# A change to a kernel

A Trainium2 kernel in Tile for eight cores. Each change is traced through the code before it is run; then its result is given, and at the end why.

## The kernel

This version passes the check below.

~~~python
import math
import concourse.bass as bass
from concourse import mybir
C8 = ("core_a", "core_b", "hbm")
BF = mybir.dt.bfloat16
F16 = mybir.dt.float16
F32 = mybir.dt.float32
ALU = mybir.AluOpType
ACTF = mybir.ActivationFunctionType
AX = mybir.AxisListType.X
E = 192
H = 12
NEXP = 16
V = 50257
NW = 9408
G8 = [list(range(8))]
EPS1, EPS2 = 1e-5, 1e-6
def input_shard_spec():
    return {
        "x": (C8, None, None, None),
        "txt": (C8, None, None),
        "L0_attn_W_o": (None, C8),
        "L0_attn_wte": (None, C8),
        "L0_ffn_wi": (C8, None, None),
        "L0_ffn_wo": (C8, None, None),
    }
def kernel(tc, ins, outs):
    nc = tc.nc
    out = outs[0]
    V_, A_, P_, T_, S_ = nc.vector, nc.scalar, nc.gpsimd, nc.tensor, nc.sync
    with tc.sbuf_pool(name="sb", bufs=1) as sb, tc.psum_pool(name="pw_", bufs=3) as pw_, tc.psum_pool(name="ps_", bufs=3) as ps_, tc.psum_pool(name="pa_", bufs=2) as pa_:
        ms = tc.manual_schedule()
        ms.__enter__()
        def st(shape, dt, name):
            return sb.tile(shape, dt, name=name)
        def ps(shape, dt, name, tag="w"):
            return {"w": pw_, "s": ps_, "a": pa_}[tag].tile(shape, dt, name=name, tag=tag)
        wsrc = st([128, 480], BF, "wsrc")
        def warm(n, tag="s"):
            junk = ps([128, 480], F32, "junk", tag)
            for i in range(n):
                T_.matmul(junk[:], ones[:], wsrc[:], start=True, stop=True)
        xs = st([48, 6, 96], BF, "xs")
        H_b = st([128, E], BF, "hb")
        rows = st([13, E], BF, "rows")
        rows_f = st([1, E], BF, "rows_f")
        pw = st([96, 2, 768], BF, "pw")
        wo_n = st([96, 2, 288], BF, "wo_n")
        pos = st([36, E], BF, "pos")
        pb = st([1, E], BF, "pb")
        rt = st([96, 2, NEXP], BF, "rt")
        lnf_row = st([128, E], BF, "lnf_row")
        def xload(q, c):
            q.dma_start(out=xs[16 * c : 16 * c + 16], in_=ins["x"][0, c].rearrange("(h q) w -> q h w", q=16))
        wte = ins["L0_attn_wte"][:].rearrange("r c -> (r c)")
        wt = st([128, NW], BF, "wt")
        wtv = wte[0 : 128 * NW].rearrange("(p f) -> p f", p=128)
        NWC = [0, 2400, 4800, 7200, NW]
        def wload(i):
            return S_.dma_start(out=wt[:, NWC[i] : NWC[i + 1]], in_=wtv[:, NWC[i] : NWC[i + 1]])
        xload(S_, 0)
        xload(A_, 1)
        xload(S_, 2)
        P_.dma_start(out=rows[0:12, :], in_=ins["L0_attn_W_qk"][:, :])
        A_.dma_start(out=pw[:], in_=ins["L0_tok_proj_w"][:].rearrange("(j p) d -> p j d", p=96))
        S_.dma_start(out=H_b[:], in_=ins["txt"][0])
        A_.preload_act_table_set("natural_log_exp_and_others")
        P_.dma_start(out=rows[12:13, :], in_=ins["L0_attn_ln_w"][:].unsqueeze(0))
        S_.dma_start(out=wo_n[:], in_=ins["L0_attn_W_o"][:].rearrange("(j p) d -> p j d", p=96))
        S_.dma_start(out=pos[:], in_=ins["L0_tok_pos_embed"][0])
        S_.dma_start(out=pb[:], in_=ins["L0_tok_proj_b"][:].unsqueeze(0))
        wload(0)
        wload(1)
        ones = st([128, 128], BF, "ones")
        V_.memset(ones[:], 1.0)
        V_.memset(wsrc[:], 0.0)
        warm(7)
        ident = st([128, 128], BF, "ident")
        P_.affine_select(ident[:], ones[:], pattern=[[-1, 128]], compare_op=ALU.is_equal, fill=0.0, base=0, channel_multiplier=1)
        epsc = st([128, 3], F32, "epsc")
        for i, v in enumerate((1e-10 / (1 + EPS1), 1e-5, 1e-11 / (1 + EPS2))):
            V_.memset(epsc[:, i : i + 1], v)
        zeros = st([128, 128], BF, "zeros")
        V_.memset(zeros[:], 0.0)
        mask = st([128, 128], BF, "mask")
        P_.affine_select(mask[:], zeros[:], pattern=[[-1, 128]], compare_op=ALU.is_ge, fill=-1e30, base=0, channel_multiplier=1)
        nreg = st([128, 2], F32, "nreg")
        P_.iota(nreg[:], pattern=[[36, 2]], base=1, channel_multiplier=1, allow_small_or_imprecise_dtypes=True)
        V_.reciprocal(nreg[:], nreg[:])
        vA = st([96, 2, 128], BF, "vA")
        P_.memset(vA[:], 0.0)
        PB = st([128, 6, 384], BF, "PB")
        P_.memset(PB[:, :, 164:220], 0.0)
        PAn = st([36, 6, 128], BF, "PAn")
        P_.memset(PAn[:], 0.0)
        for c in (164, 219):
            P_.memset(PB[:, :, c : c + 1], 1.0)
        for c in (36, 91):
            P_.memset(PAn[:, :, c : c + 1], 1.0)
        P_.dma_start(out=rows_f[:], in_=ins["L0_ffn_ln_w"][:].unsqueeze(0))
        P_.dma_start(out=rt[:], in_=ins["L0_ffn_w_router"][:].rearrange("(k p) e -> p k e", p=96))
        P_.dma_start(out=lnf_row[:], in_=ins["L0_ffn_ln_w"][:].partition_broadcast(128))
        cols = st([96, 2, 13], F32, "cols")
        w2 = st([96, 2, H], F32, "w2")
        lnAs = st([96, 2], F32, "lnAs")
        def small_rows(part):
            if part == 0:
                rps = small_rows.t = ps([96, 2, 14], BF, "rps")
                for k in range(2):
                    T_.transpose(rps[:, k, 0:13], rows[:, k * 96 : k * 96 + 96], ident[0:13, 0:13])
                return
            V_.tensor_copy(cols[:], small_rows.t[:, :, 0:13])
            V_.tensor_mul(w2[:], cols[:, :, 0:H], cols[:, :, 12:13].to_broadcast([96, 2, H]))
            A_.activation(w2[:], w2[:], ACTF.Square, scale=float((1.0 / math.sqrt(E)) ** 0.5 * (1 + EPS1) ** -0.5))
            V_.tensor_scalar(lnAs[:], cols[:, :, 12], float((1 + EPS1) ** -0.5), None, ALU.mult)
        xhT = st([96, 2, 164], BF, "xhT")
        vT = st([96, 2, 128], BF, "vT")
        qw = st([96, 2, H, 164], BF, "qw")
        def stats(src, n, dst, name):
            s6 = st([128, 6], F32, "s6" + name)
            V_.bn_stats(s6[0:n], src)
            V_.bn_aggr(dst, s6[0:n])
        ln = {}
        def ln_stats(c, n, src):
            mv = st([128, 2], F32, f"mv{c}")
            stats(src, n, mv[0:n], f"a{c}")
            rs = st([128, 1], F32, f"rs{c}")
            A_.activation(rs[0:n], mv[0:n, 1:2], ACTF.Ln, bias=epsc[0:n, 0:1])
            A_.activation(rs[0:n], rs[0:n], ACTF.Exp, scale=-0.5)
            ln[c] = (mv, rs)
        def ln_norm(c, n, src):
            mv, rs = ln[c]
            xh = ln[c] = st([128, E], BF, f"xh{c}")
            V_.tensor_scalar(xh[0:n], src, mv[0:n, 0:1], rs[0:n], ALU.subtract, ALU.mult)
        def ln_trans(c, n):
            xh = ln[c]
            xtp = ps([96, 2, 128], BF, "xtp")
            for k in range(2):
                T_.transpose(xtp[:, k, 0:n], xh[0:n, k * 96 : k * 96 + 96], ident[0:n, 0:n])
            ln[c] = xtp
        def ln_evac(c, n):
            lo, hi = (36, 164) if c else (0, 36)
            V_.tensor_copy(xhT[:, :, lo:hi], ln[c][:, :, 0:n])
        def make_vT(c, n):
            for k in range(2):
                A_.mul(vT[:, k, :] if c else vA[:, k, 0:36], ln[c][:, k, 0:n], lnAs[:, k : k + 1])
            if c == 0:
                P_.tensor_copy(vA[:, :, 92:128], vA[:, :, 0:36])
        def make_qw(lo, hi, hs, eng=V_):
            nh = hs.stop - hs.start
            eng.tensor_tensor(
                qw[:, :, hs, lo:hi],
                xhT[:, :, lo:hi].unsqueeze(2).to_broadcast([96, 2, nh, hi - lo]),
                w2[:, :, hs].unsqueeze(3).to_broadcast([96, 2, nh, hi - lo]),
                ALU.mult,
            )
        fsel = st([128, 3, 24, 6], BF, "fsel")
        P_.memset(fsel[:], 1.0)
        P_.affine_select(fsel[:], fsel[:], pattern=[[8, 3], [-1, 24], [-24, 6]], compare_op=ALU.is_equal, fill=0.0, base=0, channel_multiplier=1)
        nego = st([128, 128], BF, "nego")
        P_.memset(nego[:], -(2.0**-16))
        xp = st([48, 576], BF, "xp")
        xpv = xp[:].rearrange("p (w h v) -> p w h v", w=16, h=6)
        V_.tensor_copy(xpv[:], xs[:].rearrange("p h (v w) -> p w h v", w=16))
        small_rows(0)
        xT = st([96, 2, 4, 36], BF, "xT")
        for hf in range(2):
            xps = ps([96, 4, 3, 12], F32, "xps")
            for th in range(3):
                T_.matmul(xps[:, :, th, :].rearrange("p f c -> p c f"), xp[:, th * 192 + hf * 96 : th * 192 + hf * 96 + 96], ident[0:48, 0:48], start=True, stop=True)
            (V_.tensor_copy if hf else A_.copy)(
                xT[:, hf].rearrange("p d (c r) -> p d c r", r=3),
                xps[:].rearrange("p f t c -> p (f t) c").rearrange("p (r d) c -> p d c r", d=4),
            )
        projT = st([96, 8, E], BF, "projT")
        pjs = []
        def projtrans(g):
            pt = ps([96, 4, E], BF, "pt", "s")
            for c in range(4):
                for j in range(2):
                    T_.transpose(pt[:, c, j * 96 : j * 96 + 96], pw[:, j, (4 * g + c) * 96 : (4 * g + c + 1) * 96], ident[0:96, 0:96])
            pjs.append(pt)
        warm(2)
        projtrans(0)
        ln_stats(1, 128, H_b[:])
        small_rows(1)
        A_.copy(projT[:, 0:4, :], pjs[0][:])
        projtrans(1)
        warm(2)
        ln_norm(1, 128, H_b[:])
        ln_trans(1, 128)
        V_.tensor_copy(projT[:, 4:8, :], pjs[1][:])
        wop = ps([96, 3, E], BF, "wop")
        for m in range(3):
            for j in range(2):
                T_.transpose(wop[:, m, j * 96 : j * 96 + 96], wo_n[:, j, m * 96 : m * 96 + 96], ident[0:96, 0:96])
        hA = ps([36, E], F32, "hA", "a")
        for db in range(4):
            for hf in range(2):
                T_.matmul(hA[:], xT[:, hf, db, :], projT[:, db * 2 + hf, :], start=(db == 0 and hf == 0), stop=False)
        T_.matmul(hA[:], ident[0:36, 0:36], pos[:], start=False, stop=False)
        T_.matmul(hA[:], ones[0:1, 0:36], pb[:], start=False, stop=True)
        wol = st([96, 3 * E], BF, "wol")
        A_.copy(wol[:], wop[:].rearrange("p m d -> p (m d)"))
        ln_evac(1, 128)
        make_qw(36, 164, slice(0, 3))
        A_.copy(wt[0:1, NWC[2] : NWC[2] + 1], wol[0:1, 0:1])
        ln_stats(0, 36, hA[:])
        make_vT(1, 128)
        woT = st([96, 8, 3 * E], BF, "woT")
        with tc.collective(replica_groups=G8, shared_outs=[woT[:]], sems=1) as cc:
            (recv,) = cc.sems
            inc = cc.remote_dma_broadcast_einops(woT[:], wol[:], remote_sem=recv, repeat="R p f -> S p R f")
            cc.wait_inc(recv, inc, acquire=[woT[:]])
        for i in range(2, 4):
            wload(i)
        wt2 = st([81, 24], BF, "wt2")
        S_.dma_start(out=wt2[:], in_=wte[128 * NW : V * 24].rearrange("(p f) -> p f", p=81))
        wi = st([96, 2, 2, 768], BF, "wi")
        S_.dma_start(out=wi[:], in_=ins["L0_ffn_wi"][:].rearrange("e (k p) f -> p e k f", p=96))
        wo = st([128, 2, 6, E], BF, "wo")
        S_.dma_start(out=wo[:], in_=ins["L0_ffn_wo"][:].rearrange("e (p f) d -> p e f d", p=128))
        woh = woT[:].rearrange("p r f -> p (r f)").rearrange("p (h k d) -> p h k d", h=H, k=2)
        for g in range(1, 4):
            make_qw(36, 164, slice(3 * g, 3 * g + 3), P_)
        ln_norm(0, 36, hA[:])
        Hh = st([128, E], F32, "Hh")
        A_.copy(Hh[0:36, :], hA[:])
        nm = st([128, H], F32, "nm")
        lB = st([128, H], F32, "lB")
        rB = st([128, H], F32, "rB")
        sBs = {}
        def seg(h):
            return PB[:, h // 2, 220:384] if h % 2 else PB[:, h // 2, 0:164]
        def parts(g):
            for i0, n in ((0, 2), (1, 1)):
                odd = (3 * g + i0) % 2
                yield slice(i0, i0 + 2 * n - 1, 2), slice(3 * g + i0, 3 * g + i0 + 2 * n - 1, 2), (36 if odd else 0), (0 if odd else 128), n
        def scoresB(g):
            sB = sBs[g] = ps([128, 3, 164], F32, "sB", "s")
            for si, sh, tx, im, n in parts(g):
                o = sB[:, si, tx : tx + 128]
                T_.matmul(o, ident[:], mask[:].unsqueeze(1).to_broadcast([128, n, 128]), start=True, stop=False)
                for k in range(2):
                    T_.matmul(o, xhT[:, k, 36:164], qw[:, k, sh, 36:164], start=False, stop=(k == 1))
        def scoresBA(g):
            for si, sh, tx, im, n in parts(g):
                for k in range(2):
                    T_.matmul(sBs[g][:, si, im : im + 36], xhT[:, k, 36:164], qw[:, k, sh, 0:36], start=(k == 0), stop=(k == 1))
        def maxB(g):
            hs = slice(3 * g, 3 * g + 3)
            V_.tensor_reduce(nm[:, hs], sBs[g][:], axis=AX, op=ALU.max, negate=True)
        def expB(g):
            for i in range(3):
                h = 3 * g + i
                A_.activation(seg(h), sBs[g][:, i, :], ACTF.Exp, bias=nm[:, h : h + 1], accum_out=lB[:, h : h + 1])
        def normB(g):
            hs = slice(3 * g, 3 * g + 3)
            V_.reciprocal(rB[:, hs], lB[:, hs])
            for i in range(3):
                h = 3 * g + i
                (P_ if i == 2 and g < 3 else V_).tensor_scalar(seg(h), seg(h), rB[:, h : h + 1], None, ALU.mult)
        PA = st([36, 6, 2, 36], BF, "PA")
        mA = st([36, H], F32, "mA")
        tA = st([36, H, 36], F32, "tA")
        lA = st([36, 6, 2], F32, "lA")
        sA_ = []
        def scoresA():
            sA = ps([36, H, 36], F32, "sA")
            sA_.append(sA)
            T_.matmul(sA[:], ident[0:36, 0:36], mask[0:36, 0:36].unsqueeze(1).to_broadcast([36, H, 36]), start=True, stop=False)
            for k in range(2):
                T_.matmul(sA[:], xhT[:, k, 0:36], qw[:, k, :, 0:36], start=False, stop=(k == 1))
        def softA0():
            V_.tensor_reduce(mA[:], sA_[0][:], axis=AX, op=ALU.max)
            V_.tensor_tensor(tA[:], sA_[0][:], mA[:].unsqueeze(2).to_broadcast([36, H, 36]), ALU.subtract)
            A_.activation(PA[:].rearrange("p a b c -> p (a b) c"), tA[:], ACTF.Exp)
        def softA1():
            V_.tensor_reduce(lA[:], PA[:], axis=AX, op=ALU.add)
            V_.reciprocal(lA[:], lA[:])
            for j in range(2):
                P_.tensor_tensor(PAn[:, :, 92 * j : 92 * j + 36], PA[:, :, j, :], lA[:, :, j : j + 1].to_broadcast([36, 6, 36]), ALU.mult)
        UA = st([128, 6, E], BF, "UA")
        UB = st([128, H, E], BF, "UB")
        ups = {}
        def makeUB(g):
            up = ups[g] = ps([128, 2, E], F32, "up")
            for k in range(2):
                T_.matmul(up[:], vT[:, k, :], woh[:, 2 * g : 2 * g + 2, k, :], start=(k == 0), stop=(k == 1))
        def evUB(g, act):
            (A_.copy if act else V_.tensor_copy)(UB[:, 2 * g : 2 * g + 2, :], ups[g][:])
        def makeUA(g):
            up = ps([128, 2, E], F32, "upA")
            for j in range(2):
                for k in range(2):
                    T_.matmul(up[64 * j : 64 * j + 64], vA[:, k, 64 * j : 64 * j + 64], woh[:, 4 * g + j : 4 * g + j + 3 : 2, k, :], start=(k == 0), stop=(k == 1))
            (V_.tensor_copy if g == 1 else A_.copy)(UA[:, 2 * g : 2 * g + 2, :], up[:])
        wsum = ps([128, 24 * 20], F32, "wsum", "a")
        wsi = [0]
        def wte_row(n):
            for i in range(wsi[0], wsi[0] + n):
                T_.matmul(wsum[0:1], nego[:, 0:1], wt[:, 480 * i : 480 * i + 480], start=(i == 0), stop=False)
            wsi[0] += n
        wacc = ps([128, 3], F32, "wacc", "a")
        NCH = 36
        def wte_sum(i0, i1):
            for i in range(i0, i1):
                a = 4800 + i * 128
                T_.matmul(wacc[:, i % 3 : i % 3 + 1], wt[:, a : a + 128], ones[:, 0:1], start=(i == 0), stop=(i == NCH - 1))
        PTA = st([128, 6, 164], BF, "PTA")
        PTB = st([128, H, 128], BF, "PTB")
        def transB(g, act):
            pt = ps([128, 3, 128], BF, "ptb", "s")
            for i in range(3):
                h = 3 * g + i
                T_.transpose(pt[:, i, :], seg(h)[:, 36:164] if h % 2 else seg(h)[:, 0:128], ident[:])
            (A_.copy if act else V_.tensor_copy)(PTB[:, 3 * g : 3 * g + 3, :], pt[:])
        def transBA(p0, p1, act):
            pt = ps([128, 3, 128], BF, "ptba", "s")
            for p in range(p0, p1):
                T_.transpose(pt[:, p - p0, :], PB[:, p, 128:256], ident[:])
            (A_.copy if act else V_.tensor_copy)(PTA[:, p0:p1, 36:164], pt[:, 0 : p1 - p0, :])
        def transA(act):
            pt = ps([128, 6, 36], BF, "pta", "s")
            for p in range(6):
                T_.transpose(pt[:, p, :], PAn[:, p, :], ident[0:36, 0:36])
            (A_.copy if act else V_.tensor_copy)(PTA[:, :, 0:36], pt[:])
        aB = ps([128, E], F32, "aB", "a")
        acc = {1: aB}
        def attend(g):
            for h in range(3 * g, 3 * g + 3):
                T_.matmul(aB[:], PTB[:, h, :], UB[:, h, :], start=(h == 0), stop=False)
        def attendA(c):
            lo, hi = (36, 164) if c else (0, 36)
            if c == 0:
                acc[0] = ps([36, E], F32, "aA", "a")
            for p in range(6):
                T_.matmul(acc[c][:], PTA[:, p, lo:hi], UA[:, p, :], start=(c == 0 and p == 0), stop=(p == 5))
        wte_row(2)
        scoresB(0)
        ln_trans(0, 36)
        ln_evac(0, 36)
        make_vT(0, 36)
        wte_row(2)
        make_qw(0, 36, slice(0, 3))
        scoresBA(0)
        scoresB(1)
        maxB(0)
        lfp = ps([96, 2], F32, "lfp")
        for k in range(2):
            T_.matmul(lfp[:, k : k + 1], rows_f[:, k * 96 : k * 96 + 96], ones[0:1, 0:1], start=True, stop=True)
        lnF_ = st([96, 2], F32, "lnF")
        A_.copy(lnF_[:], lfp[:])
        rts = st([96, 2, NEXP], BF, "rts")
        for k in range(2):
            A_.mul(rts[:, k, :], rt[:, k, :], lnF_[:, k : k + 1])
        lnFs = st([96, 2], F32, "lnFs")
        A_.mul(lnFs[:], lnF_[:], float((1 + EPS2) ** -0.5))
        make_qw(0, 36, slice(3, 6))
        wte_row(1)
        scoresBA(1)
        expB(0)
        make_qw(0, 36, slice(6, 12))
        maxB(1)
        expB(1)
        wte_row(1)
        scoresB(2)
        scoresBA(2)
        maxB(2)
        expB(2)
        scoresA()
        softA0()
        wte_row(1)
        scoresB(3)
        scoresBA(3)
        wte_row(1)
        iota = st([128, 512], F16, "iota")
        P_.iota(iota[:], pattern=[[1, 512]], base=0, channel_multiplier=0, allow_small_or_imprecise_dtypes=True)
        tab = st([1, 8, 2], F16, "tab")
        P_.iota(tab[:], pattern=[[32, 8], [256, 2]], base=-1, channel_multiplier=0, allow_small_or_imprecise_dtypes=True)
        thr = st([128, 2, 2, 8, 2], F32, "thr")
        P_.iota(thr[:], pattern=[[32, 2], [0, 2], [32, 8], [256, 2]], base=32, channel_multiplier=0, allow_small_or_imprecise_dtypes=True)
        thr = thr[:].rearrange("p i c a b -> p i c (a b)")
        onesh = st([1, 128], F16, "onesh")
        P_.memset(onesh[:], 1.0)
        identh = st([128, 128], F16, "identh")
        P_.tensor_copy(identh[:], ident[:])
        jrow = st([1, 128], F16, "jrow")
        P_.iota(jrow[:].rearrange("o (a b) -> o a b", a=8), pattern=[[32, 8], [1, 16]], base=0, channel_multiplier=0, allow_small_or_imprecise_dtypes=True)
        iR = st([128, 4], F32, "iR")
        P_.iota(iR[:].rearrange("p (a b) -> p a b", a=2), pattern=[[256, 2], [16, 2]], base=0, channel_multiplier=0, allow_small_or_imprecise_dtypes=True)
        normB(0)
        maxB(3)
        expB(3)
        makeUB(0)
        makeUB(1)
        wte_row(1)
        makeUB(2)
        normB(1)
        transB(0, False)
        transBA(0, 1, False)
        wte_row(1)
        wte_sum(0, NCH)
        evUB(0, False)
        evUB(1, True)
        evUB(2, True)
        normB(2)
        transB(1, False)
        transBA(1, 3, False)
        wsm = st([128, 3], BF, "wsm")
        V_.tensor_scalar(wsm[:], wacc[:], -(2.0**-16), None, ALU.mult)
        wsv = wsum[0:1].rearrange("o (r c) -> o c r", c=24)
        for j in range(3):
            T_.matmul(wsv[:, :, 0:6], wsm[:, j : j + 1], fsel[:, j], start=False, stop=False)
        T_.matmul(wsv[:, :, 0], nego[0:81, 0:1], wt2[:], start=False, stop=True)
        avb = st([1, 24], BF, "avb")
        with nc.allow_low_precision("rounded once, as the gathered mean is"):
            V_.tensor_reduce(avb[:], wsv, axis=AX, op=ALU.add)
        avg = st([1, 8, 24], BF, "avg")
        with tc.collective(replica_groups=G8, shared_outs=[avg[:]], sems=1) as cc:
            (recv,) = cc.sems
            inc = cc.remote_dma_broadcast_einops(avg[:], avb[:], remote_sem=recv, repeat="R p f -> S p R f")
            cc.wait_inc(recv, inc, acquire=[avg[:]])
        makeUB(3)
        evUB(3, True)
        attend(0)
        normB(3)
        makeUB(4)
        evUB(4, True)
        transB(2, False)
        transBA(3, 4, True)
        attend(1)
        makeUB(5)
        evUB(5, True)
        transB(3, False)
        softA1()
        transBA(4, 6, True)
        attend(2)
        attend(3)
        tri = st([128, 128], BF, "tri")
        P_.affine_select(tri[:], ones[:], pattern=[[1, 128]], compare_op=ALU.is_ge, fill=0.0, base=0, channel_multiplier=-1)
        sel = st([128, 2, 2, 82], BF, "sel")
        P_.memset(sel[:], 1.0)
        for c, off in ((0, 0), (1, 36)):
            P_.affine_select(sel[:, c], sel[:, c], pattern=[[-1, 2], [-2, 82]], compare_op=ALU.is_equal, fill=0.0, base=off, channel_multiplier=1)
        mv = st([128, 2, 2], F32, "mvb")
        P_.memset(mv[:], 1.0)
        hc = st([128, 2, E], BF, "hc")
        P_.memset(hc[:, 0, :], 0.0)
        P_.tensor_scalar(lnf_row[:], lnf_row[:], float((1 + EPS2) ** -0.5), None, ALU.mult)
        avp = ps([96, 2], F32, "avp")
        for k in range(2):
            T_.matmul(avp[:, k : k + 1], avg[0:1].rearrange("p r f -> p (r f)")[:, k * 96 : k * 96 + 96], ones[0:1, 0:1], start=True, stop=True)
        V_.tensor_scalar(vA[:, :, 36], avp[:], 65536.0 / V, None, ALU.mult)
        V_.tensor_copy(vA[:, :, 91], vA[:, :, 36])
        transA(False)
        makeUA(0)
        makeUA(1)
        makeUA(2)
        attendA(0)
        attendA(1)
        h2 = st([128, 2, E], F32, "h2")
        warm(6)
        cs = ((0, 36, Hh[0:36, :]), (1, 128, H_b[:]))
        s6 = st([128, 2, 6], F32, "s6")
        for c, n, src in cs:
            V_.scalar_tensor_tensor(h2[0:n, c, :], acc[c][:], nreg[0:n, c : c + 1], src, ALU.mult, ALU.add)
            V_.bn_stats(s6[0:n, c, :], h2[0:n, c, :])
        for c, n, _ in cs:
            V_.bn_aggr(mv[0:n, c, :], s6[0:n, c, :])
        for c, n, _ in cs:
            V_.tensor_scalar(hc[0:n, c, :], h2[0:n, c, :], mv[0:n, c, 0:1], None, ALU.subtract)
        rr = st([128, 2, 2], F32, "rr")
        nzT = st([96, 2, 256], BF, "nzT")
        for k in range(2):
            nzp = ps([96, 256], BF, "nzp")
            for c in (1, 0):
                T_.transpose(nzp[:, c * 128 : c * 128 + 128], hc[:, c, k * 96 : k * 96 + 96], ident[:])
            (V_.tensor_copy, A_.copy)[k](nzT[:, k, :], nzp[:])
        warm(1)
        for i in range(2):
            A_.activation(rr[:, i, :], mv[:, :, 1], ACTF.Ln, bias=epsc[:, i + 1 : i + 2])
        A_.activation(rr[:], rr[:], ACTF.Exp, scale=-0.5)
        lg = ps([128, 2, NEXP], F32, "lg")
        for c in range(2):
            for k in range(2):
                T_.matmul(lg[:, c, :], nzT[:, k, c * 128 : c * 128 + 128], rts[:, k, :], start=(k == 0), stop=(k == 1))
        warm(1)
        mx = st([128, 2], F32, "mx")
        V_.tensor_reduce(mx[:], lg[:], axis=AX, op=ALU.max)
        mxb = mx[:].unsqueeze(2).to_broadcast([128, 2, NEXP])
        oh = st([128, 2, NEXP], BF, "oh")
        V_.tensor_tensor(oh[:], lg[:], mxb, ALU.is_equal)
        ls = st([128, 2, NEXP], F32, "ls")
        V_.tensor_tensor(ls[:], lg[:], mxb, ALU.subtract)
        p = st([128, 2], F32, "p")
        for c in range(2):
            A_.activation(ls[:, c, :], ls[:, c, :], ACTF.Exp, scale=rr[:, 1, c : c + 1], accum_out=p[:, c : c + 1])
        prp = ps([128, 2, NEXP], F32, "prp")
        tabr = tab[:].rearrange("o a b -> o (a b)")
        T_.matmul(prp[:], onesh[:], tabr.unsqueeze(1).to_broadcast([1, 2, NEXP]), start=True, stop=False)
        T_.matmul(prp[:, 0, :], tri[0:36, :], oh[0:36, 0, :], start=False, stop=False)
        T_.matmul(prp[:, 1, :], ones[0:36, :], oh[0:36, 0, :], start=False, stop=False)
        T_.matmul(prp[:, 1, :], tri[:], oh[:, 1, :], start=False, stop=True)
        warm(6)
        g_ = st([128, 2, NEXP], F32, "g_")
        V_.tensor_tensor(g_[:], prp[:], thr[:, 0], ALU.is_ge)
        V_.scalar_tensor_tensor(g_[:], g_[:], 4096.0, prp[:], ALU.mult, ALU.add)
        V_.reciprocal(p[:], p[:])
        V_.tensor_tensor(g_[:], g_[:], oh[:], ALU.mult)
        sc = st([128, 2], F32, "sc")
        V_.tensor_mul(sc[:], p[:], rr[:, 1, :])
        slot = st([128, 2], F32, "slot")
        V_.tensor_reduce(slot[:], g_[:], axis=AX, op=ALU.add)
        FX = 130
        fl = st([128, 2], BF, "fl")
        def dispatch(slot, tg, flag=None):
            D = [st([36, 512], BF, "DA" + tg), st([128, 512], BF, "DB" + tg)]
            xd = st([96, 8, FX], BF, "xd" + tg)
            xr = st([96, 8, FX], BF, "xr" + tg)
            for c, n in ((1, 128), (0, 36)):
                V_.tensor_scalar(D[c][:], iota[0:n], slot[0:n, c : c + 1], sc[0:n, c : c + 1], ALU.is_equal, ALU.mult)
            if flag is not None:
                V_.tensor_scalar(fl[:], slot[:], 2048.0, None, ALU.is_gt)
            if flag is None:
                V_.memset(xd[:, :, 128:130], 0.0)
            xdv = xd[:, :, 0:128].rearrange("p r (e k c) -> p k e r c", e=2, k=2)
            xdp = ps([96, 2, 8, 32], F32, "xdp" + tg, "s")
            for c, n in ((1, 128), (0, 36)):
                T_.matmul(xdp[:], hc[0:n, c, 0:96], D[c][:], start=(c == 1), stop=(c == 0))
            V_.tensor_scalar(xdv[:, 0], xdp[:], lnFs[:, 0:1], None, ALU.mult)
            if flag is not None:
                flag(xd)
            xdq = [ps([96, 8, 32], F32, "xdq" + tg, "w") for e in range(2)]
            for e in range(2):
                for c, n in ((1, 128), (0, 36)):
                    T_.matmul(xdq[e][:], hc[0:n, c, 96:192], D[c][:, e * 256 : e * 256 + 256], start=(c == 1), stop=(c == 0))
            A_.mul(xdv[:, 1, 0], xdq[0][:], lnFs[:, 1:2])
            V_.tensor_scalar(xdv[:, 1, 1], xdq[1][:], lnFs[:, 1:2], None, ALU.mult)
            with tc.collective(replica_groups=G8, shared_outs=[xr[:]], sems=1) as cc:
                (recv,) = cc.sems
                inc = cc.remote_dma_broadcast_einops(xr[:], xd[:], remote_sem=recv, rearrange="R p S f -> S p R f")
                cc.wait_inc(recv, inc, acquire=[xr[:]])
            return xr
        def combine_mat(slot, tg):
            slh = st([128, 2], F16, "slh" + tg)
            V_.tensor_copy(slh[:], slot[:])
            slp = ps([128, 164], F32, "slp" + tg)
            for c, n, lo, hi in ((0, 36, 0, 36), (1, 128, 36, 164)):
                T_.matmul(slp[:, lo:hi], slh[0:n, c : c + 1].to_broadcast([n, 128]), identh[0:n, 0:n], start=True, stop=True)
            sls = st([128, 164], F16, "sls" + tg)
            V_.tensor_copy(sls[:], slp[:])
            DT = st([128, 4, 164], BF, "DT" + tg)
            for r in range(4):
                V_.tensor_scalar(DT[:, r, :], sls[:], jv[:, r : r + 1], None, ALU.is_equal)
            return DT
        def experts(xr, tg):
            xrv = xr[:, :, 0:128].rearrange("p r (e k c) -> p e k r c", e=2, k=2)
            hT = st([128, 2, 6, 2, 8, 16], BF, "hT" + tg)
            rsend = st([128, 4, E], BF, "rsend" + tg)
            ret = st([128, 4, E], BF, "ret" + tg)
            for e in range(2):
                for f in range(6):
                    hp = ps([128, 8, 32], F32, "hp" + tg, "s" if f % 2 else "w")
                    for k in range(2):
                        T_.matmul(hp[:], wi[:, e, k, f:768:6], xrv[:, e, k], start=(k == 0), stop=(k == 1))
                    o = hT[:, e, f].rearrange("p q b c -> p b q c")
                    i_ = hp[:].rearrange("p b (q c) -> p b q c", q=2)
                    if f % 2:
                        V_.tensor_scalar(o, i_, 0.0, None, ALU.max)
                    else:
                        A_.activation(o, i_, ACTF.Relu)
            for e in range(2):
                for q in range(2):
                    yp = ps([128, E], F32, "yp" + tg)
                    for f in range(6):
                        T_.matmul(yp[:], hT[:, e, f, q], wo[:, e, f, :], start=(f == 0), stop=(f == 5))
                    if q:
                        V_.tensor_copy(rsend[:, e * 2 + q, :], yp[:])
                    else:
                        A_.copy(rsend[:, e * 2 + q, :], yp[:])
            with tc.collective(replica_groups=G8, shared_outs=[ret[:]], sems=1) as cc:
                (recv,) = cc.sems
                inc = cc.remote_dma_broadcast_einops(ret[:], rsend[:], remote_sem=recv, rearrange="R (S a) b c -> S (R a) b c")
                cc.wait_inc(recv, inc, acquire=[ret[:]])
            return ret
        def set_flag(xd):
            flp = ps([96, 1], F32, "flp")
            T_.matmul(flp[:], ones[0:36, 0:96], fl[0:36, 0:1], start=True, stop=False)
            T_.matmul(flp[:], ones[:, 0:96], fl[:, 1:2], start=False, stop=True)
            A_.copy(xd[:, :, 128:130], flp[:].unsqueeze(2).to_broadcast([96, 8, 2]))
        xr = dispatch(slot, "0", set_flag)
        s1 = st([128, 2], F32, "s1")
        V_.tensor_scalar(s1[:], rr[:, 0, :], 1.0, None, ALU.add)
        b1 = st([128, 2], F32, "b1")
        V_.scalar_tensor_tensor(b1[:], mv[:, :, 0], -1.0, rr[:, 0, :], ALU.mult, ALU.mult)
        prs = st([128, 2, NEXP], F32, "prs")
        A_.copy(prs[:], prp[:])
        warm(4)
        jps = ps([128, 1], F32, "jps")
        T_.matmul(jps[:], jrow[:], onesh[0:1, 0:1], start=True, stop=True)
        jv = st([128, 4], F32, "jv")
        V_.tensor_scalar(jv[:], iR[:], jps[:, 0:1], None, ALU.add)
        DT = combine_mat(slot, "0")
        warm(3)
        bas = st([128, 2, E], F32, "bas")
        for c, n in ((0, 36), (1, 128)):
            A_.activation(bas[0:n, c, :], h2[0:n, c, :], ACTF.Identity, bias=b1[0:n, c : c + 1], scale=s1[0:n, c : c + 1])
        base = st([128, 2, 2, E], BF, "base")
        def split_base():
            for c, n in ((0, 36), (1, 128)):
                P_.tensor_copy(base[0:n, c, 0, :], bas[0:n, c, :])
                P_.tensor_sub(base[0:n, c, 1, :], bas[0:n, c, :], base[0:n, c, 0, :])
        split_base()
        nov = st([1, 1], F32, "nov")
        V_.tensor_reduce(nov[:], xr[0:1, :, 128], axis=AX, op=ALU.max)
        novi = st([1, 1], mybir.dt.int32, "novi")
        V_.tensor_copy(novi[:], nov[:])
        ret = experts(xr, "0")
        cps = [ps([82, E], F32, "cp", "a") for par in range(2)]
        def add_base(first):
            for par in range(2):
                i = 0
                for lh in range(2):
                    for c, n in ((0, 36), (1, 128)):
                        T_.matmul(cps[par][:], sel[0:n, c, par, :], base[0:n, c, lh, :], start=(first and i == 0), stop=False)
                        i += 1
        add_base(True)
        warm(2)
        over = nc.values_load(novi[0:1, 0:1], min_val=0, max_val=1 << 20)
        with tc.If(over > 0):
            gt = st([128, 2, NEXP], F32, "gt")
            slot2 = st([128, 2], F32, "slot2")
            V_.tensor_tensor(gt[:], prs[:], thr[:, 0], ALU.is_lt)
            V_.scalar_tensor_tensor(gt[:], gt[:], 4096.0, prs[:], ALU.mult, ALU.add)
            gu = st([128, 2, NEXP], F32, "gu")
            V_.tensor_tensor(gu[:], prs[:], thr[:, 1], ALU.is_ge)
            V_.scalar_tensor_tensor(gt[:], gu[:], 4096.0, gt[:], ALU.mult, ALU.add)
            V_.tensor_scalar(gt[:], gt[:], -32.0, None, ALU.add)
            V_.tensor_tensor(gt[:], gt[:], oh[:], ALU.mult)
            V_.tensor_reduce(slot2[:], gt[:], axis=AX, op=ALU.add)
            pu = st([128, 2], F32, "pu")
            V_.tensor_tensor(gu[:], gu[:], oh[:], ALU.mult)
            V_.tensor_reduce(pu[:], gu[:], axis=AX, op=ALU.add)
            V_.tensor_mul(pu[:], pu[:], sc[:])
            xr2 = dispatch(slot2, "1")
            DT2 = combine_mat(slot2, "1")
            ret2 = experts(xr2, "1")
            for c, n, lo, hi in ((0, 36, 0, 36), (1, 128, 36, 164)):
                u = st([128, E], F32, f"u{c}")
                V_.tensor_mul(u[0:n], hc[0:n, c, :], lnf_row[0:n])
                V_.tensor_scalar(bas[0:n, c, :], u[0:n], pu[0:n, c : c + 1], None, ALU.mult)
                cp2 = ps([128, E], F32, "cp2")
                for r in range(4):
                    T_.matmul(cp2[0:n], DT2[:, r, lo:hi], ret2[:, r, :], start=(r == 0), stop=(r == 3))
                V_.tensor_tensor(bas[0:n, c, :], bas[0:n, c, :], cp2[0:n], ALU.add)
            split_base()
            add_base(False)
        for par in range(2):
            for r in range(4):
                T_.matmul(cps[par][:], DT[:, r, par:164:2], ret[:, r, :], start=False, stop=(r == 3))
        fin = st([82, 2, E], BF, "fin")
        V_.tensor_copy(fin[:, 0, :], cps[0][:])
        A_.copy(fin[:, 1, :], cps[1][:])
        gF = st([82, 8, 2 * E], BF, "gF")
        ov = out.rearrange("b (i c) e -> i b (c e)", c=2)
        halves = ((S_, 0, 16), (A_, 16, 38), (S_, 38, 60), (A_, 60, 82))
        with tc.collective(replica_groups=G8, shared_outs=[gF[lo:hi] for _, lo, hi in halves], sems=4) as cc:
            incs = [
                cc.remote_dma_broadcast_einops(gF[lo:hi], fin[lo:hi].rearrange("p c d -> p (c d)"), remote_sem=sem, repeat="R p f -> S p R f")
                for sem, (_, lo, hi) in zip(cc.sems, halves)
            ]
            for sem, inc, (_, lo, hi) in zip(cc.sems, incs, halves):
                cc.wait_inc(sem, inc, acquire=[gF[lo:hi]])
        for q, lo, hi in halves:
            q.dma_start(out=ov[lo:hi], in_=gF[lo:hi])
        ms.__exit__(None, None, None)
~~~

## The check

Each version is built for the chip and then run in the instruction-level simulator with its race detector on. The run must end, and the outputs must be finite and agree with the reference within bounds. A version can fail by a data race, a semaphore race, a deadlock, NaN or inf, wrong values, a read of memory that it has not written, or a refusal by the build. The simulator fills memory that was never written with NaN and refuses most reads of bytes that still belong to an earlier tile. Tile gives a tile its slot at its first write; tiles of one tag take their slots in the order in which the code first writes them, while other ready work may be reordered; a deadlock over slots is found when the kernel is built.

## Change 1, to the kernel above

~~~diff
--- before.py
+++ after.py
@@ -70,6 +70,8 @@
         S_.dma_start(out=pos[:], in_=ins["L0_tok_pos_embed"][0])
         S_.dma_start(out=pb[:], in_=ins["L0_tok_proj_b"][:].unsqueeze(0))
         wload(0)
+        S_.dma_start(out=rows_f[:], in_=ins["L0_ffn_ln_w"][:].unsqueeze(0))
+        S_.dma_start(out=rt[:], in_=ins["L0_ffn_w_router"][:].rearrange("(k p) e -> p k e", p=96))
         wload(1)
         ones = st([128, 128], BF, "ones")
         V_.memset(ones[:], 1.0)
@@ -97,9 +99,6 @@
             P_.memset(PB[:, :, c : c + 1], 1.0)
         for c in (36, 91):
             P_.memset(PAn[:, :, c : c + 1], 1.0)
-        P_.dma_start(out=rows_f[:], in_=ins["L0_ffn_ln_w"][:].unsqueeze(0))
-        P_.dma_start(out=rt[:], in_=ins["L0_ffn_w_router"][:].rearrange("(k p) e -> p k e", p=96))
-        P_.dma_start(out=lnf_row[:], in_=ins["L0_ffn_ln_w"][:].partition_broadcast(128))
         cols = st([96, 2, 13], F32, "cols")
         w2 = st([96, 2, H], F32, "w2")
         lnAs = st([96, 2], F32, "lnAs")
@@ -124,6 +123,8 @@
         def ln_stats(c, n, src):
             mv = st([128, 2], F32, f"mv{c}")
             stats(src, n, mv[0:n], f"a{c}")
+            if c == 0:
+                V_.tensor_copy(wt[0:1, NWC[2] : NWC[2] + 1], mv[0:1, 0:1])
             rs = st([128, 1], F32, f"rs{c}")
             A_.activation(rs[0:n], mv[0:n, 1:2], ACTF.Ln, bias=epsc[0:n, 0:1])
             A_.activation(rs[0:n], rs[0:n], ACTF.Exp, scale=-0.5)
@@ -204,7 +205,7 @@
         A_.copy(wol[:], wop[:].rearrange("p m d -> p (m d)"))
         ln_evac(1, 128)
         make_qw(36, 164, slice(0, 3))
-        A_.copy(wt[0:1, NWC[2] : NWC[2] + 1], wol[0:1, 0:1])
+        make_qw(36, 164, slice(3, 4), P_)
         ln_stats(0, 36, hA[:])
         make_vT(1, 128)
         woT = st([96, 8, 3 * E], BF, "woT")
@@ -220,46 +221,61 @@
         S_.dma_start(out=wi[:], in_=ins["L0_ffn_wi"][:].rearrange("e (k p) f -> p e k f", p=96))
         wo = st([128, 2, 6, E], BF, "wo")
         S_.dma_start(out=wo[:], in_=ins["L0_ffn_wo"][:].rearrange("e (p f) d -> p e f d", p=128))
+        S_.dma_start(out=lnf_row[:], in_=ins["L0_ffn_ln_w"][:].partition_broadcast(128))
         woh = woT[:].rearrange("p r f -> p (r f)").rearrange("p (h k d) -> p h k d", h=H, k=2)
-        for g in range(1, 4):
-            make_qw(36, 164, slice(3 * g, 3 * g + 3), P_)
-        ln_norm(0, 36, hA[:])
+        for lo in (4, 6, 9):
+            make_qw(36, 164, slice(lo, min(lo // 3 * 3 + 3, 12)), P_)
         Hh = st([128, E], F32, "Hh")
-        A_.copy(Hh[0:36, :], hA[:])
+        nmt = st([128, H], F32, "nmt")
         nm = st([128, H], F32, "nm")
+        cf = st([128, H], F32, "cf")
+        lT = st([128, H], F32, "lT")
         lB = st([128, H], F32, "lB")
         rB = st([128, H], F32, "rB")
         sBs = {}
-        def seg(h):
-            return PB[:, h // 2, 220:384] if h % 2 else PB[:, h // 2, 0:164]
-        def parts(g):
-            for i0, n in ((0, 2), (1, 1)):
-                odd = (3 * g + i0) % 2
-                yield slice(i0, i0 + 2 * n - 1, 2), slice(3 * g + i0, 3 * g + i0 + 2 * n - 1, 2), (36 if odd else 0), (0 if odd else 128), n
+        def segT(h):
+            return PB[:, h // 2, 256:384] if h % 2 else PB[:, h // 2, 0:128]
+        def segI(h):
+            return PB[:, h // 2, 220:256] if h % 2 else PB[:, h // 2, 128:164]
         def scoresB(g):
-            sB = sBs[g] = ps([128, 3, 164], F32, "sB", "s")
-            for si, sh, tx, im, n in parts(g):
-                o = sB[:, si, tx : tx + 128]
-                T_.matmul(o, ident[:], mask[:].unsqueeze(1).to_broadcast([128, n, 128]), start=True, stop=False)
-                for k in range(2):
-                    T_.matmul(o, xhT[:, k, 36:164], qw[:, k, sh, 36:164], start=False, stop=(k == 1))
-        def scoresBA(g):
-            for si, sh, tx, im, n in parts(g):
-                for k in range(2):
-                    T_.matmul(sBs[g][:, si, im : im + 36], xhT[:, k, 36:164], qw[:, k, sh, 0:36], start=(k == 0), stop=(k == 1))
+            sB = sBs[g] = ps([128, 3, 128], F32, "sB", "s")
+            T_.matmul(sB[:], ident[:], mask[:].unsqueeze(1).to_broadcast([128, 3, 128]), start=True, stop=False)
+            for k in range(2):
+                T_.matmul(sB[:], xhT[:, k, 36:164], qw[:, k, 3 * g : 3 * g + 3, 36:164], start=False, stop=(k == 1))
         def maxB(g):
-            hs = slice(3 * g, 3 * g + 3)
-            V_.tensor_reduce(nm[:, hs], sBs[g][:], axis=AX, op=ALU.max, negate=True)
+            V_.tensor_reduce(nmt[:, 3 * g : 3 * g + 3], sBs[g][:], axis=AX, op=ALU.max, negate=True)
         def expB(g):
             for i in range(3):
                 h = 3 * g + i
-                A_.activation(seg(h), sBs[g][:, i, :], ACTF.Exp, bias=nm[:, h : h + 1], accum_out=lB[:, h : h + 1])
-        def normB(g):
-            hs = slice(3 * g, 3 * g + 3)
+                A_.activation(segT(h), sBs[g][:, i, :], ACTF.Exp, bias=nmt[:, h : h + 1], accum_out=lT[:, h : h + 1])
+        sBI = []
+        def scoresI(q):
+            sI = ps([128, 6, 36], F32, "sI", "s")
+            sBI.append(sI)
+            for k in range(2):
+                T_.matmul(sI[:], xhT[:, k, 36:164], qw[:, k, 6 * q : 6 * q + 6, 0:36], start=(k == 0), stop=(k == 1))
+        def maxI(q):
+            hs = slice(6 * q, 6 * q + 6)
+            V_.tensor_reduce(nm[:, hs], sBI[q][:], axis=AX, op=ALU.max, negate=True)
+            V_.tensor_tensor(nm[:, hs], nm[:, hs], nmt[:, hs], ALU.min)
+        def expI(q):
+            for h in range(6 * q, 6 * q + 6):
+                A_.activation(segI(h), sBI[q][:, h - 6 * q, :], ACTF.Exp, bias=nm[:, h : h + 1], accum_out=lB[:, h : h + 1])
+        def corr(q):
+            hs = slice(6 * q, 6 * q + 6)
+            V_.tensor_sub(cf[:, hs], nm[:, hs], nmt[:, hs])
+            A_.activation(cf[:, hs], cf[:, hs], ACTF.Exp)
+            V_.tensor_mul(lT[:, hs], lT[:, hs], cf[:, hs])
+        def normB(q, pool):
+            hs = slice(6 * q, 6 * q + 6)
+            V_.tensor_add(lB[:, hs], lB[:, hs], lT[:, hs])
             V_.reciprocal(rB[:, hs], lB[:, hs])
-            for i in range(3):
-                h = 3 * g + i
-                (P_ if i == 2 and g < 3 else V_).tensor_scalar(seg(h), seg(h), rB[:, h : h + 1], None, ALU.mult)
+            V_.tensor_mul(cf[:, hs], cf[:, hs], rB[:, hs])
+            for h in range(6 * q, 6 * q + 6):
+                (P_ if h in pool else V_).tensor_scalar(segT(h), segT(h), cf[:, h : h + 1], None, ALU.mult)
+            for o in range(2):
+                v = PB[:, 3 * q : 3 * q + 3, 220:256] if o else PB[:, 3 * q : 3 * q + 3, 128:164]
+                P_.tensor_tensor(v, v, rB[:, 6 * q + o : 6 * q + 6 : 2].unsqueeze(2).to_broadcast([128, 3, 36]), ALU.mult)
         PA = st([36, 6, 2, 36], BF, "PA")
         mA = st([36, H], F32, "mA")
         tA = st([36, H, 36], F32, "tA")
@@ -313,7 +329,7 @@
             pt = ps([128, 3, 128], BF, "ptb", "s")
             for i in range(3):
                 h = 3 * g + i
-                T_.transpose(pt[:, i, :], seg(h)[:, 36:164] if h % 2 else seg(h)[:, 0:128], ident[:])
+                T_.transpose(pt[:, i, :], segT(h), ident[:])
             (A_.copy if act else V_.tensor_copy)(PTB[:, 3 * g : 3 * g + 3, :], pt[:])
         def transBA(p0, p1, act):
             pt = ps([128, 3, 128], BF, "ptba", "s")
@@ -336,44 +352,40 @@
                 acc[0] = ps([36, E], F32, "aA", "a")
             for p in range(6):
                 T_.matmul(acc[c][:], PTA[:, p, lo:hi], UA[:, p, :], start=(c == 0 and p == 0), stop=(p == 5))
-        wte_row(2)
+        wte_row(1)
         scoresB(0)
-        ln_trans(0, 36)
-        ln_evac(0, 36)
-        make_vT(0, 36)
-        wte_row(2)
-        make_qw(0, 36, slice(0, 3))
-        scoresBA(0)
+        maxB(0)
+        expB(0)
         scoresB(1)
-        maxB(0)
-        lfp = ps([96, 2], F32, "lfp")
-        for k in range(2):
-            T_.matmul(lfp[:, k : k + 1], rows_f[:, k * 96 : k * 96 + 96], ones[0:1, 0:1], start=True, stop=True)
-        lnF_ = st([96, 2], F32, "lnF")
-        A_.copy(lnF_[:], lfp[:])
-        rts = st([96, 2, NEXP], BF, "rts")
-        for k in range(2):
-            A_.mul(rts[:, k, :], rt[:, k, :], lnF_[:, k : k + 1])
-        lnFs = st([96, 2], F32, "lnFs")
-        A_.mul(lnFs[:], lnF_[:], float((1 + EPS2) ** -0.5))
-        make_qw(0, 36, slice(3, 6))
-        wte_row(1)
-        scoresBA(1)
-        expB(0)
-        make_qw(0, 36, slice(6, 12))
+        ln_norm(0, 36, hA[:])
         maxB(1)
         expB(1)
         wte_row(1)
+        ln_trans(0, 36)
+        ln_evac(0, 36)
+        make_qw(0, 36, slice(0, 6))
+        wte_row(2)
         scoresB(2)
-        scoresBA(2)
         maxB(2)
         expB(2)
+        make_qw(0, 36, slice(6, 12))
+        make_vT(0, 36)
+        A_.copy(Hh[0:36, :], hA[:])
+        wte_row(2)
+        scoresI(0)
+        maxI(0)
+        expI(0)
+        scoresB(3)
+        maxB(3)
+        expB(3)
+        wte_row(1)
+        scoresI(1)
+        maxI(1)
+        expI(1)
+        corr(0)
+        corr(1)
         scoresA()
-        softA0()
-        wte_row(1)
-        scoresB(3)
-        scoresBA(3)
-        wte_row(1)
+        normB(0, (2, 5))
         iota = st([128, 512], F16, "iota")
         P_.iota(iota[:], pattern=[[1, 512]], base=0, channel_multiplier=0, allow_small_or_imprecise_dtypes=True)
         tab = st([1, 8, 2], F16, "tab")
@@ -389,26 +401,31 @@
         P_.iota(jrow[:].rearrange("o (a b) -> o a b", a=8), pattern=[[32, 8], [1, 16]], base=0, channel_multiplier=0, allow_small_or_imprecise_dtypes=True)
         iR = st([128, 4], F32, "iR")
         P_.iota(iR[:].rearrange("p (a b) -> p a b", a=2), pattern=[[256, 2], [16, 2]], base=0, channel_multiplier=0, allow_small_or_imprecise_dtypes=True)
-        normB(0)
-        maxB(3)
-        expB(3)
+        softA0()
+        wte_row(1)
         makeUB(0)
         makeUB(1)
+        transB(0, False)
+        transBA(0, 2, False)
+        normB(1, (8, 11))
+        makeUB(2)
+        evUB(0, True)
+        evUB(1, True)
+        wte_sum(0, 18)
         wte_row(1)
-        makeUB(2)
-        normB(1)
-        transB(0, False)
-        transBA(0, 1, False)
+        transB(1, False)
+        transBA(2, 3, False)
+        evUB(2, True)
+        makeUB(3)
         wte_row(1)
-        wte_sum(0, NCH)
-        evUB(0, False)
-        evUB(1, True)
-        evUB(2, True)
-        normB(2)
-        transB(1, False)
-        transBA(1, 3, False)
+        evUB(3, True)
+        transB(2, False)
+        transBA(3, 5, False)
+        wte_sum(18, NCH)
         wsm = st([128, 3], BF, "wsm")
         V_.tensor_scalar(wsm[:], wacc[:], -(2.0**-16), None, ALU.mult)
+        makeUB(4)
+        evUB(4, True)
         wsv = wsum[0:1].rearrange("o (r c) -> o c r", c=24)
         for j in range(3):
             T_.matmul(wsv[:, :, 0:6], wsm[:, j : j + 1], fsel[:, j], start=False, stop=False)
@@ -421,22 +438,15 @@
             (recv,) = cc.sems
             inc = cc.remote_dma_broadcast_einops(avg[:], avb[:], remote_sem=recv, repeat="R p f -> S p R f")
             cc.wait_inc(recv, inc, acquire=[avg[:]])
-        makeUB(3)
-        evUB(3, True)
         attend(0)
-        normB(3)
-        makeUB(4)
-        evUB(4, True)
-        transB(2, False)
-        transBA(3, 4, True)
         attend(1)
+        softA1()
         makeUB(5)
         evUB(5, True)
-        transB(3, False)
-        softA1()
-        transBA(4, 6, True)
+        transB(3, True)
+        transBA(5, 6, True)
         attend(2)
-        attend(3)
+        transA(False)
         tri = st([128, 128], BF, "tri")
         P_.affine_select(tri[:], ones[:], pattern=[[1, 128]], compare_op=ALU.is_ge, fill=0.0, base=0, channel_multiplier=-1)
         sel = st([128, 2, 2, 82], BF, "sel")
@@ -448,14 +458,23 @@
         hc = st([128, 2, E], BF, "hc")
         P_.memset(hc[:, 0, :], 0.0)
         P_.tensor_scalar(lnf_row[:], lnf_row[:], float((1 + EPS2) ** -0.5), None, ALU.mult)
+        lfp = ps([96, 2], F32, "lfp")
+        for k in range(2):
+            T_.matmul(lfp[:, k : k + 1], rows_f[:, k * 96 : k * 96 + 96], ones[0:1, 0:1], start=True, stop=True)
+        lnF_ = st([96, 2], F32, "lnF")
+        V_.tensor_copy(lnF_[:], lfp[:])
+        rts = st([96, 2, NEXP], BF, "rts")
+        for k in range(2):
+            V_.tensor_scalar(rts[:, k, :], rt[:, k, :], lnF_[:, k : k + 1], None, ALU.mult)
+        lnFs = st([96, 2], F32, "lnFs")
+        V_.tensor_scalar(lnFs[:], lnF_[:], float((1 + EPS2) ** -0.5), None, ALU.mult)
         avp = ps([96, 2], F32, "avp")
         for k in range(2):
             T_.matmul(avp[:, k : k + 1], avg[0:1].rearrange("p r f -> p (r f)")[:, k * 96 : k * 96 + 96], ones[0:1, 0:1], start=True, stop=True)
-        V_.tensor_scalar(vA[:, :, 36], avp[:], 65536.0 / V, None, ALU.mult)
-        V_.tensor_copy(vA[:, :, 91], vA[:, :, 36])
-        transA(False)
+        V_.tensor_scalar(vA[:, :, 36:92:55], avp[:].unsqueeze(2).to_broadcast([96, 2, 2]), 65536.0 / V, None, ALU.mult)
         makeUA(0)
         makeUA(1)
+        attend(3)
         makeUA(2)
         attendA(0)
         attendA(1)
~~~

### Trace

1. Hunks in order.
 - (a) `rows_f` and `rt` loads move from `P_` to `S_`, between `wload(0)` and `wload(1)`. `lnf_row` leaves `P_` and is loaded on `S_` after `wo`.
 - (b) In `ln_stats`, for `c == 0`, `V_.tensor_copy(wt[0:1, NWC[2]...], mv[0:1, 0:1])` replaces the ACT copy from `wol`.
 - (c) `make_qw` on heads 3:4 is added on `P_` before `ln_stats(0)`. The later loop becomes `(4, 6, 9)`; `ln_norm(0)` and the `Hh` copy move down.
 - (d) New SBUF tiles `nmt`, `cf`, `lT`. `seg` splits into `segT`/`segI`; `scoresB` becomes text only; `scoresI`, `maxI`, `expI`, `corr` and a new `normB` appear. Tiles `sB` [128,3,128] and `sI` [128,6,36] use tag "s".
 - (e) `transB` uses `segT`.
 - (f) The main sequence is reordered, covering `wte_row`, `wte_sum`, `makeUB`, `evUB`, `transB`, `transBA`, `attend`, `softA0/1` and `transA`.
 - (g) The `lfp`/`rts`/`lnFs` block moves down and its evacuations go to `V_`. Two `vA` writes merge into one strided write.

2. Hunk (a): are the bytes present before use? `rows_f` is first read by the `lfp` matmul and `rt` by `V_.tensor_scalar(rts...)`, both far later and tile-tracked. `lnf_row` is first touched by `P_.tensor_scalar(lnf_row[:], lnf_row[:], ...)`, after the new load in program order.
 The Trainium skill says a cast during DMA is SWDGE only, so moving a load off `P_` is legal only if `ins["L0_ffn_ln_w"]` and the router are already bf16. The line that fixes the input dtypes is not printed. Other weights (`txt`, `pos`, `pb`, `wi`) reach BF tiles through `S_`, which fits bf16 inputs throughout, but this remains the one residual doubt.

3. Hunk (b): does the gate element stay harmless? `mv` is written by `bn_aggr` through `stats` just before the copy, so the source is initialised. The copy lands at column 4800, and `wload(2)` covers 4800..7200 later in the code, so the DMA overwrites it under a tracked write-after-write. `ln_stats(1)` skips the copy. The element is overwritten before `wte_sum` reads it.

4. Hunk (c): the loop gives `lo=4` → slice(4,6), `lo=6` → slice(6,9), `lo=9` → slice(9,12). With heads 0:3 on `V_` and 3:4 on `P_`, heads 0..11 are each written once for columns 36:164. Columns 0:36 come from `make_qw(0, 36, slice(0, 6))` and `slice(6, 12)`, before `scoresI(0)`, `scoresI(1)` and `scoresA` respectively. The first operand `xhT[:, :, 0:36]` follows `ln_evac(0, 36)`. Closed.

5. PB layout. For even heads `segT` is 0:128 and `segI` 128:164. For odd heads `segI` is 220:256 and `segT` 256:384. Formerly an odd segment 220:384 had text at offset 36, so text at 256: the same. `transBA` reads 128:256, which is image even, 164..219 from memsets, and image odd; no column is unwritten.

6. PSUM groups. `sB` takes 3·128·4 = 1536 bytes and `sI` 6·36·4 = 864 bytes, each within one 2 KiB bank. In `scoresB` the mask matmul has `start=True` over all 384 columns, then two accumulating matmuls over the same columns. `scoresI` starts at k=0 and accumulates at k=1. One group per bank is open, so no `first_mm` clears another's bits, as the Trainium skill's PSUM page warns. The removed image/text split in one bank takes its risk with it.

7. Softmax arithmetic. `nmt` = −maxT. `maxI` gives −maxI, and `ALU.min` with `nmt` gives −max(maxT, maxI). `cf = nm - nmt` = maxT − max ≤ 0, so `Exp` is at most 1. The sum is `lB` (image, relative to the full max) plus `lT·cf`; `rB` is its reciprocal; text is scaled by `cf·rB` and image by `rB`. That equals the joint softmax. The causal diagonal is unmasked, so `nmt` is finite. `accum_out` fills `lT` in `expB` and `lB` in `expI` for all twelve heads before `corr` and `normB` read them.

8. `normB` indices. For q=0, `rB[:, o:6:2]` has three entries for o=0 and for o=1, matching pairs 0..2 of `PB`. For q=1, 6:12:2 and 7:12:2 also have three, with pairs 3..5. The `P_` operands are all SBUF, so the GpSimd PSUM ban is not touched. Text heads 2, 5, 8, 11 go to `P_`, the rest to `V_`, with disjoint columns from the image writes.

9. Slots of tag "s", three buffers. The order is sB0, sB1, sB2, sI0, sB3, sI1, then `ptb`/`ptba` tiles. sI0 needs sB0 free: `expB(0)` precedes it. sB3 needs sB1: `expB(1)` precedes it. sI1 needs sB2: `expB(2)` precedes it. ptb0 needs sI0: `expI(0)` precedes it. The following transposes are each evacuated at once. No write waits on a later instruction.

10. Tag "w", three buffers. The order is xtp1, wop, xtp0, sA, up0..up5, lfp, avp, upA0..2.
 - sA needs the `wol` copy; up0 needs `make_vT(1)`; up1 needs `make_vT(0)`. All come earlier.
 - up2 needs `softA0`'s two V reads, which precede `makeUB(0)`.
 - up3, up4 and up5 need `evUB(0)`, `evUB(1)` and `evUB(2)`, all placed earlier.
 - upA1 needs the `lnF_` copy and upA2 the `vA` write, both earlier.

11. Tag "a", two buffers: hA, wsum, wacc, aB, aA. `wte_row(1)` first writes wsum. `wte_sum(0, 18)` needs hA free, and `A_.copy(Hh[0:36, :], hA[:])` comes before it, as does `ln_norm(0)`. `attend(0)` follows both `wsm` and `avb`. aA is also served. No cycle.

12. Does `wte_row` still total ten? 1+1+2+2+1 = 7, then three single calls: 10, or 4800 columns. `wte_sum` runs 0..17 then 18..35; `start` only at i=0, `stop` at 35. Matmuls between go to other banks, so the bits of columns 1 and 2 survive. All precede `wsm`.

13. Consumers.
 - `transBA(0, 2)` needs heads 0..3, `transB(1)` and `transBA(2, 3)` heads 3..5: `normB(0)` precedes them.
 - `transB(2)` and `transBA(3, 5)` need heads 6..9: `normB(1)` precedes them.
 - `attend(0)` and `attend(1)` use UB pairs 0..2. `attend(2)` uses pairs 3 and 4, evacuated by `evUB(3)` and `evUB(4)`. `attend(3)` uses pairs 4 and 5, after `evUB(5)`.
 - `attend(3)` precedes `attendA(1)`, whose last matmul stops aB.
 - `softA1` precedes `transA`.

14. `vA[:, :, 36:92:55]` names 36 and 91. The source `avp` is broadcast to [96,2,2], the only tensor input and from PSUM, legal on VectorE. `makeUA` follows. For cross-engine bank sharing, `ln_evac(0)` and `make_vT(0)` both read xtp0 from V and ACT; Tile orders two engines on one bank.

15. No fault was found. The riskiest new access is the in-place split normalisation of PB, closed by `corr(0)`/`corr(1)` and `normB` preceding every transpose of their heads. What remains is the unseen dtype behind step 2. The forecast is a pass.

Verdict before the run: it passes the check (chance of passing: 83 in 100).

### Result

The version passed the check.

## Why change 1 passed

A near version deadlocked:

~~~text
concourse.bass_interp.DeadlockException: Deadlock detected!
Tile aB_309 (needed by I-481, InstMatmult from kernel.py::348) is waiting for a slot of tag 'a' of pool 'pa_' (bufs=2); all of that tag's slots are held by wacc_306, wsum_305.
If the tiles on a line above must be live at the same time, raise bufs= for their tag or give some of them another tag.
Core 0, ins I-482, InstMatmult from kernel.py::348 deadlocked waiting for instruction I-481, InstMatmult from kernel.py::348 to start in instruction I-482
Core 0, ins I-483, InstMatmult from kernel.py::348 deadlocked waiting for instruction I-482, InstMatmult from kernel.py::348 to start in instruction I-483
[cut]
~~~

From that version to this one:

~~~diff
--- before.py
+++ after.py
@@ -417,5 +417,4 @@
         transBA(2, 3, False)
         evUB(2, True)
-        attend(0)
         makeUB(3)
         wte_row(1)
@@ -426,5 +425,4 @@
         wsm = st([128, 3], BF, "wsm")
         V_.tensor_scalar(wsm[:], wacc[:], -(2.0**-16), None, ALU.mult)
-        attend(1)
         makeUB(4)
         evUB(4, True)
@@ -441,4 +439,6 @@
             inc = cc.remote_dma_broadcast_einops(avg[:], avb[:], remote_sem=recv, repeat="R p f -> S p R f")
             cc.wait_inc(recv, inc, acquire=[avg[:]])
+        attend(0)
+        attend(1)
         softA1()
         makeUB(5)
~~~

The change moves almost every matmul of the middle section. The order over tag "a" of `pa_`, which has `bufs=2`, could break most easily. Seven tiles pass through it: `hA`, `wsum`, `wacc`, `aB`, `aA` and, far later, the two `cp` tiles. Once `hA` is read out, `wsum` and `wacc` hold both slots, so the first matmul of `attend(0)`, the first write of `aB`, must wait until one of them is released. That rule comes from the message: "all of that tag's slots are held by wacc_306, wsum_305".

`wacc` is released by `V_.tensor_scalar(wsm[:], wacc[:], ...)`, which needs `wte_sum(18, NCH)`. `wsum` is released by the `avb` reduction, which also needs `wsm`. In the near version `attend(0)` stood before `wte_sum(18, NCH)` on the tensor engine. The matmul that needs the slot was therefore issued ahead of the matmuls that would free it, and I-481 waited for ever.

This version writes `attend(0)` after the `wsm` and `avb` reads, so both holders are finished with no matmul of `attend` ahead of them. `aA` comes later still.

The other reorderings also hold. The tag "s" and "w" tiles are read out before their slots come round again. `corr` and `normB` finish a head before its transposes. The ten `wte_row` steps and 36 `wte_sum` steps stay complete.

The trace in hindsight. The forecast was right. Step 11 decided it: "`attend(0)` follows both `wsm` and `avb`" is the condition the near version broke. Recounted against the code: `wte_row` totals ten, giving 4800 columns; the slot orders of "s", "w" and "a" hold; and the head and pair ranges in step 13 hold. One gap: step 11's list of tag "a" leaves out the two `cp` tiles, which are first written in `add_base(True)`, long after `aB` and `aA` are read, so its conclusion stands.

Step 2 rested on input dtypes that are not printed. The run shows the build accepted the loads moved to `S_`, which settles that doubt for the check, while any chip run is not run. Step 15 named the PB normalisation as the riskiest access, though the near version failed at the tag "a" slots that step 11 had closed.

To carry over. When matmuls are reordered around a two-slot PSUM tag, check that the first write of each new tile comes, on the tensor queue, after every matmul needed to finish and release a tile holding a slot.
